# Two-layer graph attention over sixteen graphs of 512 nodes

A Trainium2 kernel in raw Bass, and a series of changes to it. Each change is traced through the code, then its result is given.

The kernel runs a three-stage pipeline over 16 batches: in step t, `front` is batch t (layer 0 and the layer 1 projections), `attend` is batch t − 1 (multi-head attention) and `finish` is batch t − 2 (gating, normalising and storing). Every engine executes its own copy of the steps: four peeled ones, a `Fori` loop of two steps per trip, and four closing ones. All ordering between engines comes from semaphores; apart from those of the start-up, the thresholds in the steps are derived by `batch.count` from the batch number, as an int in peeled steps and as an expression in `i` in the loop. Buffers such as `work_a`, `work_b`, `work_ps`, `misc_ps` and `rec` are reused by several stages, so each rewrite needs a wait that covers the last reader. `consts_made` guards the constants written at the start, and `wait_alone` repeats that wait ahead of a looped wait.

## The inputs

The reference program's inputs, by name, type and shape:

~~~text
x: float32 [16, 512, 256]
adj: int32 [16, 512, 512]
L0_gnn_W: float32 [256, 256]
L0_gnn_a: float32 [512, 1]
L1_gnn_Wq: float32 [256, 256]
L1_gnn_Wk: float32 [256, 256]
L1_gnn_Wv: float32 [256, 256]
L1_gnn_Wg: float32 [256, 512]
L1_gnn_bg: float32 [256]
~~~

## The kernel

This version passes the check below. Parts that the changes do not touch are left out, as marked.

~~~python
from contextlib import ExitStack
import concourse.bass as bass
from concourse import mybir
ALU = mybir.AluOpType
ACT = mybir.ActivationFunctionType
F32 = mybir.dt.float32
F32R = mybir.dt.float32r
BF16 = mybir.dt.bfloat16
I32 = mybir.dt.int32
P = 128
B, N, H, NH = 16, 512, 256, 8
DK = H // NH
NT = N // P
CT = H // P
GROUPS, GH = 2, 4
ALPHA = 0.2
EPS = 1e-5
SCALE = float(DK) ** -0.5
MASKED = -float(2 ** 53)
EMPTY = MASKED / 2
CONSTS = 2
S_TILES = GH * NT
ST_TILES = GH
class Batch:
    def __init__(self, base, i=None, steps=0):
        self.base, self.i, self.steps = base, i, steps
    def back(self, n):
        return Batch(self.base - n, self.i, self.steps)
    def count(self, per_batch, k):
        fixed = per_batch * self.base + k
        return fixed if self.i is None else self.i * (per_batch * self.steps) + fixed
    @property
    def index(self):
        return self.count(1, 0)
class Step:
    def __init__(self, t, i=None, steps=0):
        at = Batch(t, i, steps)
        looped = i is not None
        self.parity = t % 2
        self.front = at if looped or t < B else None
        self.attend = at.back(1) if looped or 1 <= t <= B else None
        self.finish = at.back(2) if looped or 2 <= t <= B + 1 else None
        self.first = not looped and t == 0
        self.last_load = not looped and t == B - 1
        self.at = at
def gnn_kernel(nc, x, adj, w0, a_row, wqT, wkT, wvT, wgT, bg, out):
    with ExitStack() as ctx:
        def sb(name, shape, dt=F32):
            return ctx.enter_context(nc.sbuf_tensor(name, shape, dt))
        def psum(name, shape):
            return ctx.enter_context(nc.psum_tensor(name, shape, F32))
        sems = {}
        def sem(name, per_batch):
            s = ctx.enter_context(nc.semaphore(name))
            sems[name] = per_batch
            return s, per_batch
# ... lines 57 to 93 left out
        half_bg = sb("half_bg", [P, CT])
        ident = sb("ident", [P, P])
        ident_bf = sb("ident_bf", [P, P], BF16)
        ones32 = sb("ones32", [P, DK])
        minus_half = sb("minus_half", [P, NT])
# ... lines 99 to 114 left out
        shift1 = sb("shift1", [P, NT])
        row_max = sb("row_max", [P, GROUPS, S_TILES])
        neg_parts = sb("neg_parts", [P, GROUPS, 2 * S_TILES])
        max_rows = sb("max_rows", [2 * S_TILES, GROUPS, P])
        nonempty = sb("nonempty", [P, NT])
        inv_nonempty = sb("inv_nonempty", [P, NT])
        row_flag = sb("row_flag", [P, 2, NT])
        weights_loaded, _ = sem("weights_loaded", 0)
        consts_made, _ = sem("consts_made", 0)
        ident_steps, _ = sem("ident_steps", 0)
        weights_hi, _ = sem("weights_hi", 0)
        weights_ready, _ = sem("weights_ready", 0)
        adj_loaded = sem("adj_loaded", 16)
        x_loaded = sem("x_loaded", 16)
        adj_coded = sem("adj_coded", 1)
        adjT_ready = sem("adjT_ready", 2)
        masks_ready = sem("masks_ready", 2)
        xT_ready = sem("xT_ready", 2)
        x_hi_ready = sem("x_hi_ready", 2)
        x_split = sem("x_split", 2)
        s_i_ready = sem("s_i_ready", 1)
        wh_ready = sem("wh_ready", 2)
        wh_copied = sem("wh_copied", 2)
        s_j_ready = sem("s_j_ready", 1)
        logits_masked = sem("logits_masked", NT)
        logits_sloped = sem("logits_sloped", NT)
        logits_leaky = sem("logits_leaky", NT)
        z_steps = sem("z_steps", 3)
        probs0_ready = sem("probs0_ready", NT)
        rsum0_ready = sem("rsum0_ready", 1)
        wh_scaled = sem("wh_scaled", 1)
        att0_ready = sem("att0_ready", 2)
# ... lines 147 to 170 left out
        max_turned = sem("max_turned", GROUPS)
        max_rows_copied = sem("max_rows_copied", GROUPS)
        max_rows_loaded = [sem(f"max_rows_loaded_{g}", 2 * 16) for g in range(GROUPS)]
        nonempty_ready = sem("nonempty_ready", 2)
# ... lines 175 to 181 left out
        rec_ready = sem("rec_ready", GROUPS)
        c_ready = sem("c_ready", GROUPS)
        x1T_rebuilt = sem("x1T_rebuilt", 1)
        diff_ready = sem("diff_ready", 1)
# ... lines 186 to 194 left out
        rstd1_ready = sem("rstd1_ready", 1)
        rstd1f_ready = sem("rstd1f_ready", 1)
        shift1_ready = sem("shift1_ready", 1)
        out_ready = sem("out_ready", 1)
        out_stored = sem("out_stored", 16)
        def wait(eng, s, batch, k):
            value = batch.count(s[1], k)
            if not isinstance(value, int) or value > 0:
                eng.wait_ge(s[0], value)
        def wait_alone(eng, s, batch, k):
            value = batch.count(s[1], k)
            if isinstance(value, int):
                return wait(eng, s, batch, k)
            value = eng.to_reg(value)
            eng.wait_ge(consts_made, CONSTS)
            eng.wait_ge(s[0], value)
        WORK = ["adjT", "xT", "wh", "gate", "y1", "att0", "x1T", "q", "k", "v"]
        FREED = {"adjT": masks_ready, "xT": x_split, "wh": wh_copied, "gate": tanh_ready, "y1": None,
                 "att0": att0_leaky, "x1T": x1_split, "q": q_split, "k": k_split, "v": v_copied}
        def wait_work_bank(eng, st, user, j):
            def batch_of(step, name):
                return step.finish if name in ("gate", "y1") else step.front
            n = WORK.index(user)
            for back in range(1, len(WORK) + 1):
                name = WORK[n - back]
                wrapped = back > n
                if wrapped:
                    if name in ("gate", "y1"):
                        continue
                    if st.first:
                        return
                    wait(eng, FREED[name], st.at.back(1) if st.front or st.at.base == B else Batch(B - 1), j + 1)
                    return
                here = batch_of(st, name)
                if here is None:
                    continue
                if name == "y1":
                    wait(eng, out_ready, here, 1)
                else:
                    wait(eng, FREED[name], here, j + 1)
                return
        def group_users(eng, st, kind, g):
            order = [("sum", 1), ("turn", 0), ("s_i", 0), ("turn", 1), ("sum", 0)]
            def freed(name, gg, step_back):
                if name == "sum" and gg == 1:
                    batch = st.finish
                    return batch and (rec_ready, batch, 2)
                if name == "sum":
                    return st.attend and (rec_ready, st.attend, 1)
                if name == "turn":
                    return st.attend and (max_rows_copied, st.attend, gg + 1)
                return st.front and (logits_masked, st.front, NT)
            n = order.index((kind, g))
            for m in range(n - 1, -1, -1):
                found = freed(*order[m], 0)
                if found:
                    wait(eng, *found)
                    return
            if st.finish:
                wait(eng, rec_ready, st.finish, 1)
            elif st.attend:
                wait(eng, logits_masked, st.attend, NT)
        def run(engine_step, eng):
            for t in range(4):
                engine_step(Step(t))
            with eng.Fori(0, (B - 6) // 2) as i:
                for t in (4, 5):
                    engine_step(Step(t, i, 2))
            for t in range(B - 2, B + 2):
                engine_step(Step(t))
        def split_product(pe, ps, parts, w_cols, x_cols):
            (w_hi, w_lo), (x_hi_, x_lo_) = parts
            last = None
            for ct in range(CT):
                for n, (w, xx) in enumerate(((w_hi, x_hi_), (w_lo, x_hi_), (w_hi, x_lo_))):
                    last = pe.matmul(ps, w_cols(w, ct), x_cols(xx, ct), start=(ct == 0 and n == 0),
                                     stop=(ct == CT - 1 and n == 2))
            return last
        block = ctx.enter_context(nc.Block())
        @block.sync
        def _(sp):
            sp.dma_start(work_a[:, 0, :], w0).then_inc(weights_loaded, 16)
            sp.dma_start(work_a[:, 1, :], wqT).then_inc(weights_loaded, 16)
            sp.dma_start(work_a[:, 2, :], wkT).then_inc(weights_loaded, 16)
            sp.dma_start(work_a[:, 3, :], wvT).then_inc(weights_loaded, 16)
            sp.dma_start(work_b[:, 0, :], wgT[1]).then_inc(weights_loaded, 16)
            sp.dma_start(wgc.rearrange("p c f -> p (c f)"), wgT[0]).then_inc(weights_loaded, 16)
            sp.dma_start(work_b[:, 1, 0:H], a_row[0:1, :].broadcast_to([P, H])).then_inc(weights_loaded, 16)
            sp.dma_start(a2_row[:], a_row[1:2, :].broadcast_to([P, H])).then_inc(weights_loaded, 16)
            sp.dma_start(half_bg[:], bg).then_inc(weights_loaded, 16)
            def load_adj(batch):
                sp.dma_start(adj_in[:], adj[bass.ds(batch.index, 1)].rearrange("b (t p) k -> p (b t) k", p=P)
                             ).then_inc(adj_loaded[0], 16)
            def load_x(batch):
                sp.dma_start(x_in[:], x[bass.ds(batch.index, 1)].rearrange("b (t p) f -> p (b t) f", p=P)
                             ).then_inc(x_loaded[0], 16)
            def move_max_rows(batch, g):
                wait_alone(sp, max_rows_copied, batch, g + 1)
                wait(sp, st_ready, batch.back(1), GH * NT * (g + 1))
                for r in range(2):
                    dst = q_stack[96 + r:97 + r, GH * g:GH * g + GH, :].bitcast(F32)
                    src = max_rows[S_TILES * r:S_TILES * r + S_TILES, g, :]
                    sp.dma_start(dst.rearrange("r s (t q) -> r (s t) q", q=P), src
                                 ).then_inc(max_rows_loaded[g][0], 16)
            def stack_heads(st, hh):
                rows, heads = slice(32 * hh, 32 * hh + 32), slice(2 * hh, 2 * hh + 2)
                for work, stack, places in ((work_a, q_stack, ((0, 0), (2, 32), (0, 64))),
                                            (work_b, k_stack, ((0, 0), (0, 32), (2, 64)))):
                    for part, row in places:
                        sp.dma_start(stack[row:row + 32, heads, :].bitcast(F32), work[rows, part:part + 2, :]
                                     ).then_inc(stacked[hh][0], 16)
            def step(st):
                if st.first:
                    load_adj(st.front)
                    load_x(st.front)
                if st.attend:
                    move_max_rows(st.attend, 0)
                if st.front and not st.last_load:
                    wait(sp, adj_coded, st.front, 1)
                    load_adj(st.front.back(-1))
                if st.attend:
                    move_max_rows(st.attend, 1)
                if st.finish:
                    wait(sp, out_ready, st.finish, 1)
                    sp.dma_start(out[bass.ds(st.finish.index, 1)].rearrange("b (t p) f -> p (b t) f", p=P),
                                 x1T.rearrange("p c (t f) -> p (c t) f", f=H)).then_inc(out_stored[0], 16)
                if st.front and not st.last_load:
                    wait(sp, res0_added, st.front, 2)
                    load_x(st.front.back(-1))
                if st.front:
                    wait_alone(sp, k_split, st.front, 2)
                    wait(sp, q_split, st.front, 2)
                    if st.attend:
                        wait(sp, st_ready, st.attend, GH * NT)
                    for hh in range(2):
                        stack_heads(st, hh)
                    if st.attend:
                        wait(sp, st_ready, st.attend, 2 * GH * NT)
                    for hh in range(2, 4):
                        stack_heads(st, hh)
            run(step, sp)
            sp.wait_ge(out_stored[0], 16 * B)
        @block.tensor
        def _(pe):
            def score_tiles(batch, g, first, last):
                for i in range(first, last):
                    s, qt = GH * g + i // NT, i % NT
                    n = S_TILES * g + i
                    if qt == 0:
                        wait(pe, stacked[s // 2], batch, 96)
                    wait(pe, s_maxed, batch, n - 1)
                    pe.matmul(s_ps[:, n % 2, :], q_stack[0:96, s, qt * P:(qt + 1) * P], k_stack[0:96, s, :],
                              start=True, stop=True).then_inc(s_ready[0], 1)
            def transposed_scores(batch, par, g, kt):
                if kt == 0:
                    wait(pe, max_rows_loaded[g], batch, 32)
                for h4 in range(GH):
                    s, n = GH * g + h4, (g * NT + kt) * GH + h4
                    bank = st_ps[:, n % 2, :]
                    wait(pe, probs_ready, batch, n - 1)
                    pe.matmul(bank, ident_bf[:], mask_k[:, par, kt, :], start=True, stop=False)
                    pe.matmul(bank, k_stack[0:98, s, kt * P:(kt + 1) * P], q_stack[0:98, s, :],
                              start=False, stop=True).then_inc(st_ready[0], 1)
            def attend_values(batch, par, g, kt):
                u = g * NT + kt
                wait(pe, probs_ready, batch, GH * (u + 1))
                if kt == 0:
                    wait(pe, av_copied, batch, g)
                for h4 in range(GH):
                    s = GH * g + h4
                    last = pe.matmul(av_ps[32 * h4:32 * h4 + 32, :], v[:, par, kt, DK * s:DK * s + DK],
                                     probs[:, kt, h4, :], start=(kt == 0), stop=(kt == NT - 1),
                                     skip_group_check=True)
                last.then_inc(av_done[0], 1)
            def row_sums(st, batch, g):
                wait(pe, probs_added, batch, (NT - 1) * (g + 1))
                group_users(pe, st, "sum", g)
                for h4 in range(GH):
                    last = pe.matmul(misc_ps[32 * h4:32 * h4 + 32, :], ones32[:], probs[:, NT - 1, h4, :],
                                     start=True, stop=True, skip_group_check=True)
                last.then_inc(sums_ready[0], 1)
            def turn_maxima(st, batch, g):
                wait(pe, neg_split, batch, g + 1)
                group_users(pe, st, "turn", g)
                pe.transpose(misc_ps[0:2 * S_TILES, 0:P], neg_parts[:, g, :], ident[:]).then_inc(max_turned[0], 1)
            def turn_adj(st, batch):
                wait(pe, adj_coded, batch, 1)
                for j in range(2):
                    wait_work_bank(pe, st, "adjT", j)
                    bank = work_ps[:, j, :].bitcast(BF16)
                    for a in range(2):
                        jt = 2 * j + a
                        for it in range(NT):
                            last = pe.transpose(bank[:, a * N + it * P:a * N + it * P + P],
                                                adj_code[:, it, jt * P:jt * P + P], ident_bf[:])
                    last.then_inc(adjT_ready[0], 1)
            def turn_rows(st, user, src, ready):
                for ct in range(CT):
                    wait_work_bank(pe, st, user, ct)
                    for tt in range(NT):
                        last = pe.transpose(work_ps[:, ct, tt * P:tt * P + P], src[:, tt, ct * P:ct * P + P],
                                            ident[:])
                    last.then_inc(ready[0], 1)
            def layer0_inputs(st, batch):
                wait(pe, x_split, batch, 2)
                group_users(pe, st, "s_i", 0)
                split_product(pe, misc_ps[:], ((wa1_hi, wa1_lo), (x_hi, x_lo)),
                              lambda w, ct: w[:, ct, :], lambda a, ct: a[:, ct, :]).then_inc(s_i_ready[0], 1)
                for j in range(2):
                    wait_work_bank(pe, st, "wh", j)
                    for a in range(2):
                        tt = 2 * j + a
                        last = split_product(pe, work_ps[:, j, a * H:a * H + H], ((x_hi, x_lo), (w0_hi, w0_lo)),
                                             lambda w, ct: w[:, ct, tt * P:tt * P + P], lambda a_, ct: a_[:, ct, :])
                    last.then_inc(wh_ready[0], 1)
            def attend0(st, batch):
                wait(pe, probs0_ready, batch, NT)
                wait(pe, wh_scaled, batch, 1)
                for j in range(2):
                    wait_work_bank(pe, st, "att0", j)
                    for a in range(2):
                        it = 2 * j + a
                        for jt in range(NT):
                            last = pe.matmul(work_ps[:, j, a * H:a * H + H], work_a[:, jt, it * P:it * P + P],
                                             wh[:, jt, :], start=(jt == 0), stop=(jt == NT - 1))
                    last.then_inc(att0_ready[0], 1)
            def project_qk(st, par, user, w_hi, w_lo, ready):
                for g in range(2):
                    wait_work_bank(pe, st, user, g)
                    split_product(pe, work_ps[:, g, :], ((w_hi, w_lo), (x1_hi, x1_lo)),
                                  lambda w, ct: w[:, ct, g * P:g * P + P],
                                  lambda a, ct: a[:, par, ct, :]).then_inc(ready[0], 1)
            def project_v(st, par):
                for j in range(2):
                    wait_work_bank(pe, st, "v", j)
                    for a in range(2):
                        tt = 2 * j + a
                        last = split_product(pe, work_ps[:, j, a * H:a * H + H], ((x1_hi, x1_lo), (wv_hi, wv_lo)),
                                             lambda w, ct: w[:, par, ct, tt * P:tt * P + P],
                                             lambda a_, ct: a_[:, ct, :])
                    last.then_inc(v_ready[0], 1)
            def gate(st, batch, par):
                wait(pe, c_ready, batch, 2)
                for ft in range(CT):
                    wait_work_bank(pe, st, "gate", ft)
# ... lines 440 to 448 left out
            def turn_result(st, batch):
                wait(pe, y1T_ready, batch, 1)
                for j in range(2):
                    wait_work_bank(pe, st, "y1", j)
                    for a in range(2):
                        tt = 2 * j + a
                        for ct in range(CT):
                            last = pe.transpose(work_ps[:, j, a * H + ct * P:a * H + ct * P + P],
                                                diff[:, ct, tt * P:tt * P + P], ident[:])
                    last.then_inc(y1_turned[0], 1)
            pe.wait_ge(consts_made, CONSTS)
            pe.wait_ge(weights_ready, 1)
            def step(st):
# ... lines 462 to 527 left out
        def _(act):
            def copy_hi(ready, j, dst, done, batch):
                wait(act, ready, batch, j + 1)
                act.copy(dst, work_ps[:, j, :]).then_inc(done[0], 1)
# ... lines 532 to 545 left out
            def copy_group(batch, par, g):
                wait(act, av_done, batch, NT * (g + 1))
                wait(act, mixed, batch.back(2), 1)
                act.copy(cT[:, par, g, :], av_ps[:]).then_inc(av_copied[0], 1)
            def copy_max_rows(batch, g):
                wait(act, max_turned, batch, g + 1)
                wait(act, max_rows_loaded[g], batch.back(1), 32)
                act.copy(max_rows[:, g, :], misc_ps[0:2 * S_TILES, 0:P]).then_inc(max_rows_copied[0], 1)
            def step(st):
                f, b, c, par = st.front, st.attend, st.finish, st.parity
# ... lines 556 to 561 left out
                if f:
                    wait(act, att0_ready, f.back(1), 2)
                    for j in range(2):
                        wait(act, wh_ready, f, j + 1)
                        act.copy(wh[:, 2 * j:2 * j + 2, :], work_ps[:, j, :].rearrange("p (a f) -> p a f", a=2)
                                 ).then_inc(wh_copied[0], 1)
                if b:
                    exp_unit(b, 0, 0)
# ... lines 570 to 577 left out
                if f:
                    wait(act, z_steps, f, 3)
                    for jt in range(NT):
                        wait(act, logits_leaky, f, jt + 1)
                        act.activation(work_a[:, jt, :], work_a[:, jt, :], ACT.Exp, bias=neg_max0[:, jt:jt + 1],
                                       accum_out=sum0[:, jt:jt + 1]).then_inc(probs0_ready[0], 1)
                if b:
                    exp_unit(b, 0, 2)
# ... lines 586 to 608 left out
                if f:
                    for g in range(2):
                        copy_hi(q_ready, g, work_a[:, g, :].bitcast(F32R), q_hi_ready, f)
                    for g in range(2):
                        copy_hi(k_ready, g, work_b[:, g, :].bitcast(F32R), k_hi_ready, f)
# ... lines 614 to 620 left out
                if b:
                    exp_unit(b, 1, 3)
                    copy_group(b, 1 - par, 1)
            act.wait_ge(consts_made, CONSTS)
            run(step, act)
        @block.vector
        def _(dve):
            def max_tiles(batch, par, g, first, last):
                if first == 0:
                    wait(dve, neg_split, batch.back(1), g + 1)
                for i in range(first, last):
                    qt, n = i % NT, S_TILES * g + i
                    bank = s_ps[:, n % 2, :]
                    wait_alone(dve, s_ready, batch, n + 1)
                    dve.tensor_tensor_reduce(bank, bank, mask_q[:, par, qt, :], 1.0, 2 * MASKED, ALU.add, ALU.max,
                                             row_max[:, g, i:i + 1]).then_inc(s_maxed[0], 1)
            def split_maxima(batch, g):
                wait(dve, s_maxed, batch, S_TILES * (g + 1))
                wait(dve, max_turned, batch.back(1), g + 1)
                hi, lo = neg_parts[:, g, 0:S_TILES], neg_parts[:, g, S_TILES:2 * S_TILES]
                dve.tensor_scalar(hi.bitcast(F32R), row_max[:, g, :], -1.0, None, ALU.mult
                                  ).then_inc(neg_hi_ready[0], 1)
                wait(dve, neg_hi_ready, batch, g + 1)
                dve.scalar_tensor_tensor(out=lo.bitcast(F32R), in0=row_max[:, g, :], scalar=-1.0, in1=hi,
                                         op0=ALU.mult, op1=ALU.subtract).then_inc(neg_split[0], 1)
            def flag_rows(batch, par):
                dve.tensor_scalar(nonempty[:], row_max[:, 0, 0:NT], EMPTY, None, ALU.is_gt
                                  ).then_inc(nonempty_ready[0], 1)
                wait(dve, nonempty_ready, batch, 1)
                dve.reciprocal(inv_nonempty[:], nonempty[:]).then_inc(nonempty_ready[0], 1)
                wait(dve, nonempty_ready, batch, 2)
                wait(dve, rstd1f_ready, batch.back(2), 1)
                dve.tensor_tensor(row_flag[:, par, :], nonempty[:], inv_nonempty[:], ALU.mult
                                  ).then_inc(row_flag_ready[0], 1)
            def lo_part(hi_ready, j, dst, hi, done, batch):
                wait(dve, hi_ready, batch, j + 1)
                dve.tensor_tensor(dst, work_ps[:, j, :], hi, ALU.subtract).then_inc(done[0], 1)
            def finish_group(batch, par, g):
                wait(dve, c_ready, batch, g)
                wait(dve, sums_ready, batch, g + 1)
                dve.reciprocal(rec[:], misc_ps[:]).then_inc(rec_ready[0], 1)
                wait(dve, rec_ready, batch, g + 1)
                wait(dve, av_copied, batch, g + 1)
                dve.tensor_tensor(cT[:, par, g, :], cT[:, par, g, :], rec[:], ALU.mult).then_inc(c_ready[0], 1)
            def statistics(stats, mv, src, stats_ready_, mv_ready_, batch):
                for tt in range(NT):
                    last = dve.bn_stats(stats[:, tt, :], src(tt))
                last.then_inc(stats_ready_[0], 1)
                wait_alone(dve, stats_ready_, batch, 1)
                for tt in range(NT):
                    last = dve.bn_aggr(mv[:, tt, :], stats[:, tt, :])
                last.then_inc(mv_ready_[0], 1)
            def step(st):
                f, b, c, par = st.front, st.attend, st.finish, st.parity
                if f:
                    wait(dve, adj_loaded, f, 16)
                    wait(dve, adjT_ready, f.back(1), 2)
                    dve.tensor_copy(adj_code[:], adj_in[:])
                    dve.tensor_scalar(mask_q[:, par], adj_in[:], 0.0, MASKED, ALU.is_equal, ALU.mult
                                      ).then_inc(adj_coded[0], 1)
                if b:
                    max_tiles(b, 1 - par, 1, 0, 4)
                if f:
                    wait(dve, st_ready, f.back(2), 2 * GH * NT)
                    for j in range(2):
                        wait(dve, adjT_ready, f, j + 1)
                        src = work_ps[:, j, :].bitcast(BF16).rearrange("p (a i) -> p a i", a=2)
                        dve.tensor_scalar(mask_0[:, 2 * j:2 * j + 2, :], src, 0.0, MASKED, ALU.is_le, ALU.mult)
                        dve.tensor_scalar(mask_k[:, par, 2 * j:2 * j + 2, :], src, 0.0, MASKED, ALU.is_equal,
                                          ALU.mult).then_inc(masks_ready[0], 1)
                if c:
                    finish_group(c, par, 1)
                if f:
                    wait(dve, wh_ready, f.back(1), 2)
                    for ct in range(CT):
                        lo_part(x_hi_ready, ct, x_lo[:, ct, :], x_hi[:, ct, :], x_split, f)
                if b:
                    max_tiles(b, 1 - par, 1, 4, 6)
                if f:
                    wait(dve, x1T_ready, f.back(1), 2)
                    wait_alone(dve, wh_copied, f, 2)
                    for tt in range(NT):
                        last = dve.tensor_tensor_reduce(y[:, tt, :], wh[:, tt, :], a2_row[:], 1.0, 0.0, ALU.mult,
                                                        ALU.add, s_j[:, tt:tt + 1])
                    last.then_inc(s_j_ready[0], 1)
                    wait(dve, s_i_ready, f, 1)
                    for hh in range(4):
                        wait_alone(dve, stacked[hh], f.back(1), 96)
                    wait_alone(dve, masks_ready, f, 2)
                    for jt in range(NT):
                        dve.tensor_tensor_reduce(work_a[:, jt, :], misc_ps[:], mask_0[:, jt, :], 1.0, 4 * MASKED,
                                                 ALU.add, ALU.max, max_i[:, jt:jt + 1]
                                                 ).then_inc(logits_masked[0], 1)
                    wait(dve, logits_masked, f, NT)
                    wait(dve, s_j_ready, f, 1)
                    dve.tensor_tensor(z_max[:], max_i[:], s_j[:], ALU.add).then_inc(z_steps[0], 1)
                    wait(dve, z_steps, f, 1)
                    dve.tensor_scalar(z_slope[:], z_max[:], -ALPHA, None, ALU.mult).then_inc(z_steps[0], 1)
                    wait(dve, z_steps, f, 2)
                    dve.scalar_tensor_tensor(out=neg_max0[:], in0=z_max[:], scalar=-1.0, in1=z_slope[:],
                                             op0=ALU.mult, op1=ALU.min).then_inc(z_steps[0], 1)
                    for jt in range(NT):
                        wait(dve, logits_sloped, f, jt + 1)
                        dve.scalar_tensor_tensor(out=work_a[:, jt, :], in0=work_a[:, jt, :],
                                                 scalar=s_j[:, jt:jt + 1], in1=work_b[:, jt, :], op0=ALU.add,
                                                 op1=ALU.max).then_inc(logits_leaky[0], 1)
                if b:
# ... lines 728 to 736 left out
                if f:
                    wait(dve, probs0_ready, f, NT)
                    dve.reciprocal(rsum0[:], sum0[:]).then_inc(rsum0_ready[0], 1)
                if b:
                    max_tiles(b, 1 - par, 1, 12, 16)
# ... lines 742 to 767 left out
                if f:
# ... lines 769 to 772 left out
                    for g in range(2):
                        lo_part(q_hi_ready, g, work_a[:, 2 + g, :].bitcast(F32R), work_a[:, g, :], q_split, f)
                    for g in range(2):
                        lo_part(k_hi_ready, g, work_b[:, 2 + g, :].bitcast(F32R), work_b[:, g, :], k_split, f)
                    max_tiles(f, par, 0, 0, 16)
                    split_maxima(f, 0)
                    flag_rows(f, par)
            dve.memset(ones32[:], 1.0)
            dve.memset(minus_half[:], -0.5)
            dve.memset(wa1_lo[:].bitcast(F32), 1.0)
            dve.memset(k_stack[96:98].bitcast(F32), 1.0).then_inc(consts_made, 1)
            dve.wait_ge(weights_loaded, 9 * 16)
            staged = [(work_a[:, 0, :], w0_hi, w0_lo), (work_a[:, 1, :], wq_hi, wq_lo),
                      (work_a[:, 2, :], wk_hi, wk_lo), (work_a[:, 3, :], wv_hi, wv_lo),
                      (work_b[:, 0, :], wgx_hi, wgx_lo)]
            flat = "p c f -> p (c f)"
            for src, hi, _lo in staged:
                dve.tensor_copy(hi.rearrange(flat), src).then_inc(weights_hi, 1)
            dve.wait_ge(weights_hi, 5)
            for src, hi, lo in staged:
                dve.tensor_tensor(lo.rearrange(flat), src, hi.rearrange(flat), ALU.subtract)
            dve.tensor_scalar(half_bg[:], half_bg[:], 0.5, None, ALU.mult)
            for ct in range(CT):
                dve.tensor_tensor_reduce(y[:, ct, :], work_a[:, 0, ct * H:ct * H + H], work_b[:, 1, 0:H], 1.0, 0.0,
                                         ALU.mult, ALU.add, wa1[:, ct:ct + 1]).then_inc(weights_hi, 1)
            dve.wait_ge(weights_hi, 7)
            dve.wait_ge(consts_made, CONSTS)
            for ct in range(CT):
                dve.tensor_scalar(wa1_hi[:, ct, :], ident[:], 0.0, wa1[:, ct:ct + 1], ALU.mult, ALU.add
                                  ).then_inc(weights_hi, 1)
            dve.wait_ge(weights_hi, 9)
            for ct in range(CT):
                last = dve.tensor_scalar(wa1_lo[:, ct, :], wa1_hi[:, ct, :], -1.0, wa1[:, ct:ct + 1], ALU.mult,
                                         ALU.add)
            last.then_inc(weights_ready, 1)
            run(step, dve)
        @block.gpsimd
        def _(pool):
            pool.memset(ident[:], 0.0).then_inc(ident_steps, 1)
            pool.wait_ge(ident_steps, 1)
            pool.affine_select(out=ident[:], in_=ident[:], compare_op=ALU.not_equal, fill=1.0, base=0,
                               pattern=[[-1, P]], channel_multiplier=1).then_inc(ident_steps, 1)
            pool.wait_ge(ident_steps, 2)
            pool.tensor_copy(ident_bf[:], ident[:]).then_inc(consts_made, 1)
            def add_unit(batch, g, kt):
                wait(pool, av_done, batch, g * NT + kt + 1)
                if kt > 1:
                    wait(pool, probs_added, batch, (NT - 1) * g + kt - 1)
                pool.tensor_tensor(probs[:, kt], probs[:, kt], probs[:, kt - 1], ALU.add
                                   ).then_inc(probs_added[0], 1)
            def inverse_std(mv, var, rstd, mv_ready_, var_ready_, rstd_ready_, batch):
                wait_alone(pool, mv_ready_, batch, 1)
                pool.tensor_scalar(var[:], mv[:, :, 1], EPS, 1.0, ALU.add, ALU.mult).then_inc(var_ready_[0], 1)
                wait(pool, var_ready_, batch, 1)
                pool.tensor_tensor(rstd[:], var[:], minus_half[:], ALU.pow).then_inc(rstd_ready_[0], 1)
            def step(st):
                f, b, c, par = st.front, st.attend, st.finish, st.parity
                if c:
                    wait(pool, out_stored, c.back(1), 16)
                    wait(pool, x1_split, c, 2)
                    pool.tensor_tensor(x1T[:], x1_hi[:, par], x1_lo[:, par], ALU.add).then_inc(x1T_rebuilt[0], 1)
                    wait(pool, x1T_rebuilt, c, 1)
                    wait(pool, c_ready, c, 2)
                    wait(pool, y1_turned, c.back(1), 2)
                    pool.tensor_tensor(diff[:], x1T[:], cT[:, par], ALU.subtract).then_inc(diff_ready[0], 1)
                if f:
                    wait(pool, s_j_ready, f, 1)
                    for jt in range(NT):
                        wait_alone(pool, logits_masked, f, jt + 1)
                        pool.tensor_scalar(work_b[:, jt, :], work_a[:, jt, :], s_j[:, jt:jt + 1], ALPHA, ALU.add,
                                           ALU.mult).then_inc(logits_sloped[0], 1)
                if b:
                    add_unit(b, 0, 1)
                if c:
                    wait(pool, mixed, c, 1)
                    pool.tensor_tensor(diff[:], mix[:], x1T[:], ALU.add).then_inc(y1T_ready[0], 1)
                if f:
                    wait_alone(pool, rsum0_ready, f, 1)
                    for jt in range(NT):
                        last = pool.tensor_scalar(wh[:, jt, :], wh[:, jt, :], rsum0[:, jt:jt + 1], 1.0, ALU.mult,
                                                  ALU.mult)
                    last.then_inc(wh_scaled[0], 1)
                if c:
                    inverse_std(mv1, var1, rstd1, mv1_ready, var1_ready, rstd1_ready, c)
                if b:
                    add_unit(b, 0, 2)
                if f:
                    for j in range(2):
                        wait(pool, att0_leaky, f, j + 1)
                        pool.tensor_tensor(y[:, 2 * j:2 * j + 2, :], y[:, 2 * j:2 * j + 2, :],
                                           x_in[:, 2 * j:2 * j + 2, :], ALU.add).then_inc(res0_added[0], 1)
                    inverse_std(mv0, var0, rstd0, mv0_ready, var0_ready, rstd0_ready, f)
                if b:
                    for g, kt in ((0, 3), (1, 1), (1, 2), (1, 3)):
                        add_unit(b, g, kt)
            pool.wait_ge(consts_made, CONSTS)
            run(step, pool)
def kernel(x, adj, L0_gnn_W, L0_gnn_a, L1_gnn_Wq, L1_gnn_Wk, L1_gnn_Wv, L1_gnn_Wg, L1_gnn_bg):
    import numpy as _np
    import concourse.bacc as _bacc
    from concourse import mybir as _mybir
    from concourse.bass_utils import run_bass_kernel_spmd as _run
    def tiles(w):
        w = _np.asarray(w)
        return _np.ascontiguousarray(w.reshape(-1, P, w.shape[1]).transpose(1, 0, 2).reshape(P, -1))
    def by_block(w):
        wT = _np.asarray(w).T.reshape(H, GH, 2, DK).transpose(0, 2, 1, 3).reshape(H, H)
        return tiles(wT)
    wg = _np.asarray(L1_gnn_Wg)
    ins = {
# ... lines 883 to 889 left out
    args = [nc.dram_tensor(f"in_{k}", a.shape, _mybir.dt.from_np(a.dtype), kind="ExternalInput").ap()
            for k, a in ins.items()]
    args.append(nc.dram_tensor("out_x", (B, N, H), F32, kind="ExternalOutput").ap())
# ... lines 893 to 896 left out
~~~

## The check

Each version is built for the chip and then run in the instruction-level simulator with its race detector on. The run must end, and the outputs must be finite and agree with the reference within bounds. A version can fail by a data race (a PSUM bank conflict among them), a semaphore race, a deadlock, NaN or inf, wrong values, a read of memory that it has not written, or a refusal by the build. The simulator fills memory that was never written with NaN and refuses most reads of bytes that still belong to an earlier tile.

## Change 1, to the kernel above

~~~diff
--- before.py
+++ after.py
@@ -18,7 +18,7 @@
 SCALE = float(DK) ** -0.5
 MASKED = -float(2 ** 53)
 EMPTY = MASKED / 2
-CONSTS = 2
+CONSTS = 7
 S_TILES = GH * NT
 ST_TILES = GH
 class Batch:
@@ -121,7 +121,6 @@
         row_flag = sb("row_flag", [P, 2, NT])
         weights_loaded, _ = sem("weights_loaded", 0)
         consts_made, _ = sem("consts_made", 0)
-        ident_steps, _ = sem("ident_steps", 0)
         weights_hi, _ = sem("weights_hi", 0)
         weights_ready, _ = sem("weights_ready", 0)
         adj_loaded = sem("adj_loaded", 16)
@@ -255,10 +254,10 @@
             elif st.attend:
                 wait(eng, logits_masked, st.attend, NT)
         def run(engine_step, eng):
-            for t in range(4):
+            for t in (0, 1):
                 engine_step(Step(t))
-            with eng.Fori(0, (B - 6) // 2) as i:
-                for t in (4, 5):
+            with eng.Fori(0, (B - 4) // 2) as i:
+                for t in (2, 3):
                     engine_step(Step(t, i, 2))
             for t in range(B - 2, B + 2):
                 engine_step(Step(t))
@@ -273,6 +272,7 @@
         block = ctx.enter_context(nc.Block())
         @block.sync
         def _(sp):
+            stage_a = work_a.rearrange("p (w c) f -> p w c f", w=2)
             sp.dma_start(work_a[:, 0, :], w0).then_inc(weights_loaded, 16)
             sp.dma_start(work_a[:, 1, :], wqT).then_inc(weights_loaded, 16)
             sp.dma_start(work_a[:, 2, :], wkT).then_inc(weights_loaded, 16)
@@ -656,7 +656,6 @@
                 wait(dve, hi_ready, batch, j + 1)
                 dve.tensor_tensor(dst, work_ps[:, j, :], hi, ALU.subtract).then_inc(done[0], 1)
             def finish_group(batch, par, g):
-                wait(dve, c_ready, batch, g)
                 wait(dve, sums_ready, batch, g + 1)
                 dve.reciprocal(rec[:], misc_ps[:]).then_inc(rec_ready[0], 1)
                 wait(dve, rec_ready, batch, g + 1)
@@ -680,6 +679,7 @@
                                       ).then_inc(adj_coded[0], 1)
                 if b:
                     max_tiles(b, 1 - par, 1, 0, 4)
+                    split_maxima_wait = None
                 if f:
                     wait(dve, st_ready, f.back(2), 2 * GH * NT)
                     for j in range(2):
@@ -705,7 +705,7 @@
                     last.then_inc(s_j_ready[0], 1)
                     wait(dve, s_i_ready, f, 1)
                     for hh in range(4):
-                        wait_alone(dve, stacked[hh], f.back(1), 96)
+                        wait(dve, stacked[hh], f.back(1), 96)
                     wait_alone(dve, masks_ready, f, 2)
                     for jt in range(NT):
                         dve.tensor_tensor_reduce(work_a[:, jt, :], misc_ps[:], mask_0[:, jt, :], 1.0, 4 * MASKED,
@@ -782,6 +782,7 @@
             dve.memset(wa1_lo[:].bitcast(F32), 1.0)
             dve.memset(k_stack[96:98].bitcast(F32), 1.0).then_inc(consts_made, 1)
             dve.wait_ge(weights_loaded, 9 * 16)
+            dve.wait_ge(consts_made, 1)
             staged = [(work_a[:, 0, :], w0_hi, w0_lo), (work_a[:, 1, :], wq_hi, wq_lo),
                       (work_a[:, 2, :], wk_hi, wk_lo), (work_a[:, 3, :], wv_hi, wv_lo),
                       (work_b[:, 0, :], wgx_hi, wgx_lo)]
@@ -808,12 +809,12 @@
             run(step, dve)
         @block.gpsimd
         def _(pool):
-            pool.memset(ident[:], 0.0).then_inc(ident_steps, 1)
-            pool.wait_ge(ident_steps, 1)
+            pool.memset(ident[:], 0.0).then_inc(consts_made, 1)
+            pool.wait_ge(consts_made, 2)
             pool.affine_select(out=ident[:], in_=ident[:], compare_op=ALU.not_equal, fill=1.0, base=0,
-                               pattern=[[-1, P]], channel_multiplier=1).then_inc(ident_steps, 1)
-            pool.wait_ge(ident_steps, 2)
-            pool.tensor_copy(ident_bf[:], ident[:]).then_inc(consts_made, 1)
+                               pattern=[[-1, P]], channel_multiplier=1).then_inc(consts_made, 1)
+            pool.wait_ge(consts_made, 3)
+            pool.tensor_copy(ident_bf[:], ident[:]).then_inc(consts_made, 4)
             def add_unit(batch, g, kt):
                 wait(pool, av_done, batch, g * NT + kt + 1)
                 if kt > 1:
~~~

The change folds `ident_steps` into `consts_made`, peels two opening steps instead of four, removes the `c_ready` wait from `finish_group`, makes the `stacked` waits plain, adds a `consts_made` wait on `dve`, and adds two unused names. Two things are to be checked: whether `rec` is rewritten only after the previous group's multiply has read it, and whether each `consts_made` threshold implies the writes its waiter needs.

`finish_group` now starts with `wait(dve, sums_ready, batch, g + 1)` and rewrites `rec` by `dve.reciprocal(rec[:], misc_ps[:])`. The previous reader of `rec` is the multiply that ends the other group's call, and it raises only `c_ready`. In step 17 `front` and `attend` are `None`, so `finish_group(c, par, 1)` is the vector step's first call, and no printed wait there covers group 0's multiply. The printed lines then do not show that order to be kept, inside `run(step, dve)`.

`consts_made` gets 1 from the `k_stack` memset on `dve` and 1, 1 and 4 from `pool`. The thresholds 2, 3 and 7 each need every increment that can come before them. `dve.wait_ge(consts_made, 1)` does not: neither memset stands behind a wait, so either can bring the count to 1, and the value does not say which one has finished. This is a semaphore race, and it is met first because the wait precedes `run`. The staged copies read only `work_a` and `work_b`, so a chip would not be harmed by this wait.

Verdict: it fails with a semaphore race.

Result: the version failed with a semaphore race.

~~~text
SemaphoreRace: DVE (I-4164) waits for semaphore $101 consts_made >= 1, which can be met by Pool (I-5609) (incremented it to 1) and also by Pool (I-5609) (incremented it to 1), DVE (I-4161) (incremented it to 2), Pool (I-5611) (incremented it to 3), Pool (I-5615) (incremented it to 7): on hardware the wait may pass after either.
~~~

## Change 2, to the kernel above

~~~diff
--- before.py
+++ after.py
@@ -705,7 +705,7 @@
                     last.then_inc(s_j_ready[0], 1)
                     wait(dve, s_i_ready, f, 1)
                     for hh in range(4):
-                        wait_alone(dve, stacked[hh], f.back(1), 96)
+                        wait(dve, stacked[hh], f.back(1), 96)
                     wait_alone(dve, masks_ready, f, 2)
                     for jt in range(NT):
                         dve.tensor_tensor_reduce(work_a[:, jt, :], misc_ps[:], mask_0[:, jt, :], 1.0, 4 * MASKED,
~~~

The change replaces `wait_alone` by `wait` for the four `stacked` semaphores that the vector engine waits on before it writes the masked logits into `work_a`. Two things are to be checked: whether each looped `stacked[hh]` wait still compares against the previous batch's full count without the `consts_made` wait before it, and whether `work_a` is overwritten only after all `stack_heads` transfers have read it.

Both helpers form the threshold by `batch.count(s[1], k)`, and for an int `wait_alone` returns `wait`, so the peeled steps are untouched. In the loop, `wait` hands the expression straight to `eng.wait_ge`, which `wait(dve, s_i_ready, f, 1)` does just above. `stack_heads` issues six transfers of 16 per `hh`, 96 a batch; in body step 4, `f.back(1)` is batch 2i + 3, complete at 192i + 384. The dropped wait held nothing back: `dve` passed `dve.wait_ge(consts_made, CONSTS)` before `run(step, dve)`, and no printed line lowers that count.

The writes to `work_a` stand behind all four `hh` waits. The Trainium skill's page "DMA: Bandwidth & Descriptors" says that a transfer's full increment arrives only after its data has landed, so its reads are over. The current batch cannot fill the count early: `sp` issues its transfers after `wait(sp, q_split, st.front, 2)`, and `dve` raises `q_split` after the masked logits. `work_a` is free when it is overwritten.

Verdict: it passes the check.

Result: the version passed the check.

## Change 3, to the kernel above

~~~diff
--- before.py
+++ after.py
@@ -18,7 +18,7 @@
 SCALE = float(DK) ** -0.5
 MASKED = -float(2 ** 53)
 EMPTY = MASKED / 2
-CONSTS = 2
+CONSTS = 7
 S_TILES = GH * NT
 ST_TILES = GH
 class Batch:
@@ -121,7 +121,6 @@
         row_flag = sb("row_flag", [P, 2, NT])
         weights_loaded, _ = sem("weights_loaded", 0)
         consts_made, _ = sem("consts_made", 0)
-        ident_steps, _ = sem("ident_steps", 0)
         weights_hi, _ = sem("weights_hi", 0)
         weights_ready, _ = sem("weights_ready", 0)
         adj_loaded = sem("adj_loaded", 16)
@@ -255,10 +254,10 @@
             elif st.attend:
                 wait(eng, logits_masked, st.attend, NT)
         def run(engine_step, eng):
-            for t in range(4):
+            for t in (0, 1):
                 engine_step(Step(t))
-            with eng.Fori(0, (B - 6) // 2) as i:
-                for t in (4, 5):
+            with eng.Fori(0, (B - 4) // 2) as i:
+                for t in (2, 3):
                     engine_step(Step(t, i, 2))
             for t in range(B - 2, B + 2):
                 engine_step(Step(t))
@@ -273,6 +272,7 @@
         block = ctx.enter_context(nc.Block())
         @block.sync
         def _(sp):
+            stage_a = work_a.rearrange("p (w c) f -> p w c f", w=2)
             sp.dma_start(work_a[:, 0, :], w0).then_inc(weights_loaded, 16)
             sp.dma_start(work_a[:, 1, :], wqT).then_inc(weights_loaded, 16)
             sp.dma_start(work_a[:, 2, :], wkT).then_inc(weights_loaded, 16)
@@ -680,6 +680,7 @@
                                       ).then_inc(adj_coded[0], 1)
                 if b:
                     max_tiles(b, 1 - par, 1, 0, 4)
+                    split_maxima_wait = None
                 if f:
                     wait(dve, st_ready, f.back(2), 2 * GH * NT)
                     for j in range(2):
@@ -808,12 +809,12 @@
             run(step, dve)
         @block.gpsimd
         def _(pool):
-            pool.memset(ident[:], 0.0).then_inc(ident_steps, 1)
-            pool.wait_ge(ident_steps, 1)
+            pool.memset(ident[:], 0.0).then_inc(consts_made, 1)
+            pool.wait_ge(consts_made, 2)
             pool.affine_select(out=ident[:], in_=ident[:], compare_op=ALU.not_equal, fill=1.0, base=0,
-                               pattern=[[-1, P]], channel_multiplier=1).then_inc(ident_steps, 1)
-            pool.wait_ge(ident_steps, 2)
-            pool.tensor_copy(ident_bf[:], ident[:]).then_inc(consts_made, 1)
+                               pattern=[[-1, P]], channel_multiplier=1).then_inc(consts_made, 1)
+            pool.wait_ge(consts_made, 3)
+            pool.tensor_copy(ident_bf[:], ident[:]).then_inc(consts_made, 4)
             def add_unit(batch, g, kt):
                 wait(pool, av_done, batch, g * NT + kt + 1)
                 if kt > 1:
~~~

The change counts the `ident` steps on `consts_made`, with `CONSTS` now 7, peels two opening steps instead of four before a longer loop, and adds two unused names. Two things are to be checked: whether the waits of the first looped step, `finish` starting at batch 0, get thresholds matching what has been produced, and whether each `consts_made` threshold is reached only after the writes it guards.

For `t` of 2 and 3 a looped `Step` sets `front`, `attend` and `finish`, with parity 0 and 1; a peeled `Step` sets the same three. Six trips cover steps 2 to 13, and the tail covers 14 to 17. At `i` = 0 in step 2, `finish` is batch 0, so `wait(pool, out_stored, c.back(1), 16)` asks for 16·(−1) + 16 = 0 and passes, which is right with nothing stored. `wait(dve, adj_loaded, f, 16)` asks for 48, and `sp` issues three loads in steps 0 and 1. Each trip adds 32 to both, two batches of 16.

`consts_made` receives 1 from the `k_stack` memset and 1, 1 and 4 from `pool`. The `affine_select` waits for 2; `pool`'s later increments lie behind that wait, so 2 needs both memsets. The copy waits for 3, which adds the `affine_select`, and 7 adds the copy. The `k_stack` memset stands behind no wait, so the chain always completes. The two new names feed no instruction.

Verdict: it passes the check.

Result: the version passed the check.

## Change 4, to the kernel above

This one passes the check and is taken as given; a later change starts from it.

~~~diff
--- before.py
+++ after.py
@@ -205,7 +205,7 @@
             value = batch.count(s[1], k)
             if isinstance(value, int):
                 return wait(eng, s, batch, k)
-            value = eng.to_reg(value)
+            value = eng.snap(value)
             eng.wait_ge(consts_made, CONSTS)
             eng.wait_ge(s[0], value)
         WORK = ["adjT", "xT", "wh", "gate", "y1", "att0", "x1T", "q", "k", "v"]
~~~

## Change 5, to the kernel above

~~~diff
--- before.py
+++ after.py
@@ -782,6 +782,7 @@
             dve.memset(wa1_lo[:].bitcast(F32), 1.0)
             dve.memset(k_stack[96:98].bitcast(F32), 1.0).then_inc(consts_made, 1)
             dve.wait_ge(weights_loaded, 9 * 16)
+            dve.wait_ge(consts_made, 1)
             staged = [(work_a[:, 0, :], w0_hi, w0_lo), (work_a[:, 1, :], wq_hi, wq_lo),
                       (work_a[:, 2, :], wk_hi, wk_lo), (work_a[:, 3, :], wv_hi, wv_lo),
                       (work_b[:, 0, :], wgx_hi, wgx_lo)]
~~~

The change adds a vector-engine wait for `consts_made` to reach 1, after the weights have loaded and before the staged copies. Two things are to be checked: whether the code after the wait is correct whichever of the `k_stack` memset and the `ident_bf` copy raised `consts_made` to 1, and whether the wait can always be met by increments already issued or independent of `dve`.

`consts_made` has two sources of 1 each: `dve.memset(k_stack[96:98].bitcast(F32), 1.0).then_inc(consts_made, 1)` and `pool.tensor_copy(ident_bf[:], ident[:]).then_inc(consts_made, 1)`. The existing waits ask for `CONSTS`, which is 2, and so need both. The new wait asks for 1. `pool` reaches its copy through `ident_steps`, which it raises itself, and `dve` reaches the wait behind nine weight transfers. No line orders the two increments, so either can come first, and a count of 1 does not say whether `k_stack` or `ident_bf` has been written. Two unordered producers can each satisfy the wait, which is a semaphore race.

The code behind the wait tolerates both cases. The staged copies and subtractions read `work_a`, `work_b` and the `hi` arrays, and `ident` is read after `dve.wait_ge(consts_made, CONSTS)`, so a chip would not be harmed. The wait can always be met, because the `k_stack` memset is issued ahead of it with no wait of its own. Only the check's rule is broken, and that fails the version.

Verdict: it fails with a semaphore race.

Result: the version failed with a semaphore race.

~~~text
SemaphoreRace: DVE (I-5355) waits for semaphore $101 consts_made >= 1, which can be met by DVE (I-5352) (incremented it to 1) and also by Pool (I-7219) (incremented it to 2): on hardware the wait may pass after either.
~~~

## Change 6, on top of change 3

~~~diff
--- before.py
+++ after.py
@@ -656,7 +656,6 @@
                 wait(dve, hi_ready, batch, j + 1)
                 dve.tensor_tensor(dst, work_ps[:, j, :], hi, ALU.subtract).then_inc(done[0], 1)
             def finish_group(batch, par, g):
-                wait(dve, c_ready, batch, g)
                 wait(dve, sums_ready, batch, g + 1)
                 dve.reciprocal(rec[:], misc_ps[:]).then_inc(rec_ready[0], 1)
                 wait(dve, rec_ready, batch, g + 1)
@@ -783,6 +782,7 @@
             dve.memset(wa1_lo[:].bitcast(F32), 1.0)
             dve.memset(k_stack[96:98].bitcast(F32), 1.0).then_inc(consts_made, 1)
             dve.wait_ge(weights_loaded, 9 * 16)
+            dve.wait_ge(consts_made, 1)
             staged = [(work_a[:, 0, :], w0_hi, w0_lo), (work_a[:, 1, :], wq_hi, wq_lo),
                       (work_a[:, 2, :], wk_hi, wk_lo), (work_a[:, 3, :], wv_hi, wv_lo),
                       (work_b[:, 0, :], wgx_hi, wgx_lo)]
~~~

The change removes the `c_ready` wait at the head of `finish_group` and adds a vector-engine wait for `consts_made` to reach 1 before the staged copies. Two things are to be checked: whether the code after the new wait is correct whichever engine's increment met it, and whether the reciprocal into `rec` is ordered after the previous group's multiply by `rec`.

In the version it starts from, `pool.memset(ident[:], 0.0).then_inc(consts_made, 1)` runs with no wait before it, and so does the `k_stack` memset on `dve`, which also adds 1. `pool` adds 1 and 4 more, each behind its own wait for 2 and 3. Those thresholds, and `CONSTS` of 7, each imply every earlier increment. The new `dve.wait_ge(consts_made, 1)` can be met by either memset, so passing it shows neither `k_stack` nor `ident` to be written. The staged code reads only `work_a`, `work_b` and the `hi` arrays, so a chip would not be harmed, but a threshold that two unordered engines can each reach is a semaphore race.

`rec` is a second risk. The reciprocal now waits for `sums_ready` only, whereas the previous group's multiply raises `c_ready`. In step 17 `front` and `attend` are `None`, so `finish_group(c, par, 1)` opens the vector step with no printed wait covering that multiply. This lies inside `run(step, dve)`, so the start-up wait is met first.

Verdict: it fails with a semaphore race.

Result: the version failed with a semaphore race.

~~~text
SemaphoreRace: DVE (I-4164) waits for semaphore $101 consts_made >= 1, which can be met by Pool (I-5617) (incremented it to 1) and also by Pool (I-5617) (incremented it to 1), DVE (I-4161) (incremented it to 2), Pool (I-5619) (incremented it to 3), Pool (I-5623) (incremented it to 7): on hardware the wait may pass after either.
~~~

## Change 7, on top of change 4

~~~diff
--- before.py
+++ after.py
@@ -255,10 +255,10 @@
             elif st.attend:
                 wait(eng, logits_masked, st.attend, NT)
         def run(engine_step, eng):
-            for t in range(4):
+            for t in (0, 1):
                 engine_step(Step(t))
-            with eng.Fori(0, (B - 6) // 2) as i:
-                for t in (4, 5):
+            with eng.Fori(0, (B - 4) // 2) as i:
+                for t in (2, 3):
                     engine_step(Step(t, i, 2))
             for t in range(B - 2, B + 2):
                 engine_step(Step(t))
@@ -273,6 +273,7 @@
         block = ctx.enter_context(nc.Block())
         @block.sync
         def _(sp):
+            stage_a = work_a.rearrange("p (w c) f -> p w c f", w=2)
             sp.dma_start(work_a[:, 0, :], w0).then_inc(weights_loaded, 16)
             sp.dma_start(work_a[:, 1, :], wqT).then_inc(weights_loaded, 16)
             sp.dma_start(work_a[:, 2, :], wkT).then_inc(weights_loaded, 16)
@@ -680,6 +681,7 @@
                                       ).then_inc(adj_coded[0], 1)
                 if b:
                     max_tiles(b, 1 - par, 1, 0, 4)
+                    split_maxima_wait = None
                 if f:
                     wait(dve, st_ready, f.back(2), 2 * GH * NT)
                     for j in range(2):
@@ -705,7 +707,7 @@
                     last.then_inc(s_j_ready[0], 1)
                     wait(dve, s_i_ready, f, 1)
                     for hh in range(4):
-                        wait_alone(dve, stacked[hh], f.back(1), 96)
+                        wait(dve, stacked[hh], f.back(1), 96)
                     wait_alone(dve, masks_ready, f, 2)
                     for jt in range(NT):
                         dve.tensor_tensor_reduce(work_a[:, jt, :], misc_ps[:], mask_0[:, jt, :], 1.0, 4 * MASKED,
~~~

The change peels two opening steps instead of four, lengthens the `Fori` loop to match, makes the `stacked` waits plain and adds two unused names. Two things are to be checked: whether waits on earlier batches, such as `out_stored` for `c.back(1)`, get valid thresholds in the first looped step, and whether the plain `stacked` waits still hold back the writes to `work_a`.

In the loop `count` gives `i` times twice the per-batch count, plus `per_batch * base + k`. In step 2 `c` has base 0, so `wait(pool, out_stored, c.back(1), 16)` asks for 32i − 16 + 16 = 32i. That is 0 on the first trip, when nothing has been stored, and 32 in step 4, when batches 0 and 1 must be. In step 3 it is 32i + 16, batches 0 to 2i. Six trips run steps 2 to 13, and the tail resumes at 14, so no batch is skipped or repeated.

`stack_heads` raises each `stacked[hh]` by six transfers of 16. For step 2, `f.back(1)` is batch 1, and the plain wait asks for 192, the two calls of steps 0 and 1. Batch 2's transfers cannot contribute: `sp` waits for `q_split` of batch 2, which `dve` raises after the masked logits. All four waits precede the first write to `work_a`, and `consts_made` was already awaited before `run(step, dve)`, so the writes stay held back. The two new names feed no instruction.

Verdict: it passes the check.

Result: the version passed the check.

## Change 8, on top of change 7

~~~diff
--- before.py
+++ after.py
@@ -205,7 +205,7 @@
             value = batch.count(s[1], k)
             if isinstance(value, int):
                 return wait(eng, s, batch, k)
-            value = eng.snap(value)
+            value = eng.to_reg(value)
             eng.wait_ge(consts_made, CONSTS)
             eng.wait_ge(s[0], value)
         WORK = ["adjT", "xT", "wh", "gate", "y1", "att0", "x1T", "q", "k", "v"]
@@ -273,7 +273,6 @@
         block = ctx.enter_context(nc.Block())
         @block.sync
         def _(sp):
-            stage_a = work_a.rearrange("p (w c) f -> p w c f", w=2)
             sp.dma_start(work_a[:, 0, :], w0).then_inc(weights_loaded, 16)
             sp.dma_start(work_a[:, 1, :], wqT).then_inc(weights_loaded, 16)
             sp.dma_start(work_a[:, 2, :], wkT).then_inc(weights_loaded, 16)
@@ -681,7 +680,6 @@
                                       ).then_inc(adj_coded[0], 1)
                 if b:
                     max_tiles(b, 1 - par, 1, 0, 4)
-                    split_maxima_wait = None
                 if f:
                     wait(dve, st_ready, f.back(2), 2 * GH * NT)
                     for j in range(2):
@@ -707,7 +705,7 @@
                     last.then_inc(s_j_ready[0], 1)
                     wait(dve, s_i_ready, f, 1)
                     for hh in range(4):
-                        wait(dve, stacked[hh], f.back(1), 96)
+                        wait_alone(dve, stacked[hh], f.back(1), 96)
                     wait_alone(dve, masks_ready, f, 2)
                     for jt in range(NT):
                         dve.tensor_tensor_reduce(work_a[:, jt, :], misc_ps[:], mask_0[:, jt, :], 1.0, 4 * MASKED,
~~~

The change returns `wait_alone` to `eng.to_reg`, restores `wait_alone` for the `stacked` semaphores and deletes two unused names, keeping the loop that starts at step 2. Two things are to be checked: whether the registers that `to_reg` takes in the loop body fit and hold the current iteration's count, and whether the first looped step's waits on earlier batches match what the peeled steps produced.

`wait_alone` calls `eng.to_reg(value)` inside the `Fori` body, just ahead of the wait that uses it, so each trip forms the value anew: for `max_rows_copied` in step 2 it is 2·(2i + 1) + g + 1 = 4i + 3 + g. A looped `Step` always sets `front`, `attend` and `finish`, so a body of steps 2 and 3 makes exactly the calls of the printed kernel's body of steps 4 and 5; on `sp` that is three per step, six in all. The printed kernel builds, and only the constant terms differ, so the registers fit.

Steps 0 and 1 issue three adjacency loads, and `wait(dve, adj_loaded, f, 16)` in step 2 asks for 16·2 + 16 = 48. They call `stack_heads` twice per `hh`, 192 increments, which is the threshold for batch 1. Nothing has been stored, and `out_stored` for `c.back(1)` asks for 0. Six trips end at step 13 and the tail starts at 14, so `finish` covers batches 0 to 15 and the closing wait for 16·16 is met.

Verdict: it passes the check.

Result: the version passed the check.
